# A change to a kernel

A Trainium2 kernel in raw Bass. Each change is traced through the code before it is run; then its result is given, and at the end why.

## The inputs

From the reference program:

~~~python
kernel_name = 'mk_perceiver_d1_seqx_r2_171e0f'
~~~

The reference program's inputs, by name, type and shape:

~~~text
x: float32 [16, 64, 512]
ctx_1024: float32 [16, 1601, 512]
L0_xattn_Wq: float32 [512, 512]
L0_xattn_Wk: float32 [512, 512]
L0_xattn_Wv: float32 [512, 512]
L0_xattn_Wp: float32 [512, 512]
L0_xattn_bp: float32 [512]
L0_attn_Wq: float32 [512, 512]
L0_attn_bq: float32 [512]
L0_attn_Wk: float32 [512, 512]
L0_attn_bk: float32 [512]
L0_attn_Wv: float32 [512, 512]
L0_attn_bv: float32 [512]
L0_attn_Wo: float32 [512, 512]
L0_attn_bo: float32 [512]
L0_ffn_W_fc: float32 [2048, 512]
L0_ffn_W_proj: float32 [512, 2048]
~~~

## The kernel

This version passes the check below. Parts that the changes do not touch are left out, as marked.

~~~python
import numpy as np
import concourse.bass as bass
from concourse import mybir
from contextlib import ExitStack
F32 = mybir.dt.float32
F32R = mybir.dt.float32r
ALU = mybir.AluOpType
ACT = mybir.ActivationFunctionType
AX = mybir.AxisListType
B, N, M, D = 16, 64, 1601, 512
H, DH = 16, 32
FF = 2048
P = 128
DC = D // P
MP = M + M % 2
TOK = B * N
TT = TOK // P
JT = -(-M // P)
# ... lines 19 to 21 left out
KC = -(-MP // KW)
KWL = MP - (KC - 1) * KW
NBLK = H * DH // P
HB = P // DH
HQ = HB * N
# ... lines 27 to 41 left out
SQ = 32
ROW_N = 9
LAST_SUM = 7
PIECES = ((0, 4), (4, 8), (8, JT))
SUMS = JT - 1
LAST_V = (3, 6, 9, VT - 1)
AHEAD_OUT = 4
ROWS_AHEAD, BIASED = 3, 5
# ... lines 50 to 58 left out
    at = place(unit) - RING
    if at in (KEYS, -1):
# ... lines 61 to 66 left out
        mem, spikes = 0.0, 0
# ... lines 68 to 81 left out
def three_passes(pe, out, left, right):
    for c in range(DC):
        for n, (a, b) in enumerate(((0, 0), (1, 0), (0, 1))):
            mm = pe.matmul(out, left(a, c), right(b, c),
                           start=(c == 0 and n == 0), stop=(c == DC - 1 and n == 2))
    return mm
def reached(eng, sem, count):
    if isinstance(count, int) and count <= 0:
        return
    eng.wait_ge(sem, count)
# ... lines 92 to 96 left out
class Context:
    def __init__(self, nc, ctx):
        self.raw = ctx.enter_context(nc.sbuf_tensor("y_raw", [P, DC * MP], F32))
        self.parts = ctx.enter_context(nc.sbuf_tensor("y_parts", [P, 2, DC, MP], F32R))
        self.keep = ctx.enter_context(nc.sbuf_tensor("w_keep", [P, 2, DC, D], F32R))
        raw = self.raw
        parts = self.parts[:].rearrange("p s c m -> p s (c m)")
        self.rows = raw[:, 0:DC * TOK]
# ... lines 105 to 112 left out
        at = BY_QUARTER[t // TILES] + t % TILES * P
        return self.parts[:, s, c, at:at + P]
    def quarter(self, q):
        at, w = kchunk(q)
        return self.raw[:, DC * at:DC * (at + w)].rearrange("p (c m) -> p c m", c=DC)
    def part(self, s, q):
        at, w = kchunk(q)
        return self.parts[:, s, :, at:at + w]
class Shared:
    def __init__(self, nc, ctx, context):
        sb = lambda n, s, d=F32: ctx.enter_context(nc.sbuf_tensor(n, s, d))
        sem = lambda n: ctx.enter_context(nc.semaphore(n))
# ... lines 125 to 128 left out
        self.context = context
# ... lines 130 to 133 left out
def prologue(nc, x, yT, wq, wk, q_dram, sh, ident, ones, s_ps):
    ctx = ExitStack()
    with ctx:
        sb = lambda n, s, d=F32: ctx.enter_context(nc.sbuf_tensor(n, s, d))
        sem = lambda n: ctx.enter_context(nc.semaphore(n))
        HALF = TT // 2
# ... lines 140 to 145 left out
        xnT = sb("p_xnT", [P, 2, DC, TOK], F32R)
# ... lines 147 to 151 left out
        t_ps = [ctx.enter_context(nc.psum_tensor(f"p_t{i}", [P, 512], F32)) for i in range(4)]
# ... lines 153 to 162 left out
        def _(sp):
            def rows(n):
# ... lines 165 to 175 left out
            for n in range(NQ - 1):
                half, i = half_of(n)
# ... lines 178 to 188 left out
        def _(dve):
            def norm(half):
                tiles = range(half * HALF, (half + 1) * HALF)
                at = slice(half * HALF, (half + 1) * HALF)
                step = half * (2 * HALF + 5)
# ... lines 194 to 273 left out
        def _(pe):
            def turn(half):
                for t in range(half * HALF, (half + 1) * HALF):
# ... lines 277 to 279 left out
                    for c in range(DC):
                        mm = pe.transpose(t_ps[t % 4][:, c * P:(c + 1) * P], xs[:, t, c * P:(c + 1) * P], ident[:])
                    mm.then_inc(turned, 1)
            def product(n, c, a, b, start=False, stop=False):
                half, i = half_of(n)
                return pe.matmul(q_bank[n % 4], wq_s[:, a, c, i * P:(i + 1) * P],
                                 xnT[:, b, c, half * HT:(half + 1) * HT], start=start, stop=stop)
            def first_queries(units):
# ... lines 288 to 297 left out
                for n in units:
                    for c in range(DC):
                        mm = product(n, c, 0, 1, stop=(c == DC - 1))
                    mm.then_inc(sh.q_ps, 1)
            def queries(units):
                for n in units:
                    half, i = half_of(n)
# ... lines 305 to 316 left out
def cross_attention(nc, x, yT, y_left, v_left, q_dram, o_dram, wv, wp, bp, awq, sh, ident, ones, s_ps):
    ctx = ExitStack()
    with ctx:
        sb = lambda n, s, d=F32: ctx.enter_context(nc.sbuf_tensor(n, s, d))
        sem = lambda n: ctx.enter_context(nc.semaphore(n))
# ... lines 322 to 325 left out
        with ExitStack() as first:
            first.enter_context(nc.sbuf_tensor("first_blocks", [P, NBLK - 1, JT, HQ], F32))
# ... lines 328 to 355 left out
        def bank(unit):
# ... lines 357 to 369 left out
        def stored(q):
# ... lines 371 to 378 left out
        def _(sp):
            def load(batch, q):
# ... lines 381 to 435 left out
        def _(pool):
            def totals(b, i, tiles=JT):
                done, at = len(PIECES) * (NBLK * b + i), SUMS * (NBLK * b + i)
                acc = fold[:, i, :]
# ... lines 440 to 455 left out
            for t in range(BIASED):
                if t == ROWS_AHEAD:
                    pool.wait_ge(x_late, 16)
                rows = y.w_raw if t < ROWS_AHEAD else x_rows
                pool.tensor_tensor(rows[:, t, :], rows[:, t, :], y.w_raw[:, ROWS_AHEAD, :], ALU.add)
        @block.scalar
        def _(act):
            def key(b, i, c):
# ... lines 464 to 466 left out
                unit = KC * i + c
# ... lines 468 to 602 left out
        def _(dve):
# ... lines 604 to 611 left out
            def wide(i):
# ... lines 613 to 631 left out
            def row_of_peaks(b, i):
                block = NBLK * b + i
                step = ROW_N * block
                first = slice(0, SQ)
# ... lines 636 to 655 left out
            def subtract(b, i):
# ... lines 657 to 743 left out
        def _(pe):
# ... lines 745 to 749 left out
            def keys(b, i, c):
                at, w = kchunk(c)
                unit = KC * i + c
# ... lines 753 to 772 left out
            def scores(b, i, h):
# ... lines 774 to 779 left out
                for t in range(a, z):
                    for g in range(HB):
                        rows = slice(g * DH, (g + 1) * DH)
                        for side in range(2):
                            at = t * P + side * N
                            mm = pe.matmul(s_ps[side * N:(side + 1) * N, g, (t - a) * N:(t - a + 1) * N],
# ... lines 786 to 789 left out
            def weigh(b, i, at=small_ps, summed=JT):
# ... lines 791 to 801 left out
                for g in range(HB):
                    mm = pe.matmul(at[g * DH:(g + 1) * DH, N:2 * N], ones[:, 0:DH], fold[:, i, g * N:(g + 1) * N],
                                   start=True, stop=(summed == JT))
                for t in range(summed, JT):
                    m = jtile(t)
                    for g in range(HB):
                        mm = pe.matmul(at[g * DH:(g + 1) * DH, N:2 * N], ones[0:m, 0:DH],
                                       prob[0:m, i, t, g * N:(g + 1) * N], start=False, stop=(t == JT - 1))
                mm.then_inc(pv_ok, 1)
# ... lines 811 to 889 left out
class OutputAndNorm:
    HALF = TT // 2
    def __init__(self, nc, ctx, tag, x, xnT, rows, ident, product, turn, there=0, biased_rows=None):
        sb = lambda n, s, d=F32: ctx.enter_context(nc.sbuf_tensor(f"{tag}_{n}", s, d))
        sem = lambda n: ctx.enter_context(nc.semaphore(f"{tag}_{n}"))
        self.x, self.xnT, self.ident = x, xnT, ident
# ... lines 896 to 898 left out
        self.biased, self.added, self.step, self.var_ok, self.root_ok = (
            sem("biased"), sem("added"), sem("step"), sem("var"), sem("root"))
        self.xn_ok, self.full, self.turned, self.hi_ok, self.lo_ok = (
            sem("xn_ok"), sem("full"), sem("turned"), sem("hi_ok"), sem("lo_ok"))
# ... lines 903 to 906 left out
    def pe_turn(self, pe, tiles):
        for t in tiles:
            pe.wait_ge(self.xn_ok, t + 1)
            if t >= 4:
                pe.wait_ge(self.lo_ok, t - 3)
            for c in range(DC):
                mm = pe.transpose(self.turn[t][:, c * P:(c + 1) * P], self.xn[:, t, c * P:(c + 1) * P],
                                  self.ident[:])
            mm.then_inc(self.turned, 1)
    def act_root(self, act, half):
        at = slice(half * self.HALF, (half + 1) * self.HALF)
        act.wait_ge(self.var_ok, half + 1)
        act.activation(self.ve[:, 1, at], self.ve[:, 0, at], ACT.Sqrt).then_inc(self.root_ok, 1)
    def act_high(self, act, tiles):
        for t in tiles:
            act.wait_ge(self.turned, t + 1)
            act.activation(self.xnT[:, 0, :, t * P:(t + 1) * P],
                           self.turn[t].rearrange("p (c q) -> p c q", c=DC), ACT.Copy).then_inc(self.hi_ok, 1)
    def dve_low(self, dve, tiles):
        for t in tiles:
            dve.wait_ge(self.hi_ok, t + 1)
            dve.tensor_tensor(self.xnT[:, 1, :, t * P:(t + 1) * P],
                              self.turn[t].rearrange("p (c q) -> p c q", c=DC),
                              self.xnT[:, 0, :, t * P:(t + 1) * P].bitcast(F32), ALU.subtract).then_inc(self.lo_ok, 1)
    def dve_add(self, dve, tiles):
        x = self.x
        for t in tiles:
# ... lines 934 to 936 left out
            else:
                reached(dve, self.biased, t + 1 - BIASED)
                row = self.biased_rows[:, t, :] if t < ROWS_AHEAD else self.xn[:, t, :]
            reached(dve, self.full, t + 1 - self.there)
            dve.tensor_tensor(x[:, t, :], self.product[t], row, ALU.add).then_inc(self.added, 1)
            dve.wait_ge(self.added, t + 1)
            dve.bn_stats(self.stats[:, t, :], x[:, t, :]).then_inc(self.step, 1)
            self.n += 1
    def dve_norm(self, dve, half):
        mv, ve, step = self.mv, self.ve, self.step
        tiles = range(half * self.HALF, (half + 1) * self.HALF)
        at = slice(half * self.HALF, (half + 1) * self.HALF)
        dve.wait_ge(step, self.n)
        for t in tiles:
            dve.bn_aggr(mv[:, t, :], self.stats[:, t, :]).then_inc(step, 1)
            self.n += 1
        dve.wait_ge(step, self.n)
        dve.tensor_scalar_add(ve[:, 0, at], mv[:, at, 1], EPS).then_inc(self.var_ok, 1)
        dve.wait_ge(self.root_ok, half + 1)
        dve.reciprocal(ve[:, 2, at], ve[:, 1, at]).then_inc(step, 1)
        self.n += 1
        for out, a, b in ((3, 2, 2), (4, 3, 0)):
            dve.wait_ge(step, self.n)
            dve.tensor_tensor(ve[:, out, at], ve[:, a, at], ve[:, b, at], ALU.mult).then_inc(step, 1)
            self.n += 1
        dve.wait_ge(step, self.n)
        dve.tensor_scalar(ve[:, 3, at], ve[:, 4, at], -0.5, 1.5, ALU.mult, ALU.add).then_inc(step, 1)
        self.n += 1
        dve.wait_ge(step, self.n)
        dve.tensor_tensor(ve[:, 4, at], ve[:, 2, at], ve[:, 3, at], ALU.mult).then_inc(step, 1)
        self.n += 1
        dve.wait_ge(step, self.n)
        for t in tiles:
            dve.tensor_scalar(self.xn[:, t, :], self.x[:, t, :], mv[:, t, 0:1], ve[:, 4, t:t + 1],
                              ALU.subtract, ALU.mult).then_inc(self.xn_ok, 1)
def attention_and_feed_forward(nc, x, attn_w, attn_b, wo, bo, alibi, w_ffn, context, x_sb, xnT, ident, out, s_ps):
# ... lines 973 to 992 stand in the diff
        sb = lambda n, s, d=F32: ctx.enter_context(nc.sbuf_tensor(n, s, d))
        sem = lambda n: ctx.enter_context(nc.semaphore(n))
        bv_sb, b_col = sb("bv_sb", [P, D]), sb("b_col", [P, 2, NBLK])
        small = sb("sa_small", [P, CHAIN, 3, H])
        t_bank = ctx.enter_context(nc.psum_tensor("t_bank", [P, 512], F32))[:]
        o_banks = ctx.enter_context(nc.psum_tensor("o_banks", [P, 2, 512], F32))
        ring = ctx.enter_context(nc.psum_tensor("ring_bank", [P, 512], F32))[:]
        wide = [s_ps[:, n, :] for n in range(4)]
        o_bank = [o_banks[:, n, :] for n in range(2)]
        o_ps = o_banks[:, :, 0:4 * N].rearrange("p a (b i q) -> p a b i q", b=2, i=2)
        co = OutputAndNorm(nc, ctx, "co", x_sb, xnT, context.rows, ident, wide + [ring] + wide[1:], [t_bank] + o_bank + wide[:1] + [t_bank] + o_bank + [ring], AHEAD_OUT,
                           context.w_raw)
        so = OutputAndNorm(nc, ctx, "so", x_sb, xnT, context.rows, ident,
                           [ring] * HALF + [t_bank, ring, t_bank, o_bank[0]], wide + wide)
        with ExitStack() as attn:
            sa = lambda n, s, d=F32: attn.enter_context(nc.sbuf_tensor(n, s, d))
            qT, kT = sa("qT", [P, NBLK, TOK]), sa("kT", [P, NBLK, TOK])
            al_sb = sa("al_sb", [P, 4, 4 * N])
            w_qk = sa("aw_raw", [P, 2, DC, D])
# ... lines 1012 to 1018 stand in the diff
        v_sb = context.rows.rearrange("p (t d) -> p t d", t=TT)
        v_sw = w_qk[:].rearrange("p a c e -> p (a c) e")
# ... lines 1021 to 1029 stand in the diff
                                                        sem("v_full"), sem("v_out"))
        wo_in, wo_hi, wo_lo, al_in = sem("wo_in"), sem("wo_hi"), sem("wo_lo"), sem("al_in")
        sw_in = [sem(f"sa_sw_in{n}") for n in range(TT // 2)]
        s_full, s_out, max_ok, sub_ok, exp_ok = sem("sa_s_full"), sem("sa_s_out"), sem("sa_max"), sem("sa_sub"), sem("sa_exp")
        sum_ok, rec_ok, pr_ok = sem("sa_sum"), sem("sa_rec"), sem("sa_pr")
        turned, pT_ok, pv_ok, o_hi, o_lo = (sem("sa_turned"), sem("sa_pT"), sem("sa_pv"), sem("sa_o_hi"), sem("sa_o_lo"))
# ... lines 1036 to 1044 stand in the diff
        def turn_bank(t, n):
            bank = t_bank if t < 5 else wide[2 * ((t - 5) % 2) + n]
            return bank.rearrange("p (j b q) -> p j b q", j=4, b=2)
        def qk_unit(u):
            return u // 8, u // 4 % 2, u % 4
        def qk_bank(u):
# ... lines 1051 to 1077 stand in the diff
                at = slice(2 * pair, 2 * pair + 2)
                sp.wait_ge(v_out, 2 * pair + 2)
                sp.dma_start(v_sw[0:N, at, :], v_sb[N:P, at, :]).then_inc(sw_in[pair], 16)
                sp.dma_start(v_sw[N:P, at, :], v_sb[0:N, at, :]).then_inc(sw_in[pair], 16)
            sp.dma_start(bo_row, bo.rearrange("(a d) -> a d", a=1).broadcast_to((P, D))).then_inc(bo_in, 16)
            sp.dma_start(w_raw[1], attn_w[1].rearrange("(c p) e -> p c e", p=P)).then_inc(aw_in[1], 16)
            for n, b in enumerate(attn_b[:2]):
                sp.dma_start(b_col[:, n, :], b).then_inc(b_in, 16)
            sp.dma_start(bv_sb[:], attn_b[2].rearrange("(a d) -> a d", a=1).broadcast_to((P, D))).then_inc(bv_in, 16)
            sp.dma_start(al_sb[:].rearrange("p g k -> p (g k)"), alibi.broadcast_to((P, H * N))).then_inc(al_in, 16)
            sp.wait_ge(co.biased, TT - BIASED)
            sp.wait_ge(co.added, ROWS_AHEAD)
            sp.dma_start(w_raw[2], attn_w[2].rearrange("(c p) e -> p c e", p=P)).then_inc(aw_in[2], 16)
            sp.wait_ge(aw_lo, 2)
            sp.dma_start(context.w_raw, wo.rearrange("(c p) e -> p c e", p=P)).then_inc(wo_in, 16)
# ... lines 1093 to 1102 stand in the diff
            sp.wait_ge(stored, 16 * TT)
        @block.gpsimd
        def _(pool):
            def subtract(t):
                k = t % CHAIN
                pool.wait_ge(max_ok, t + 1)
                pool.tensor_tensor(sc[:, k], sc[:, k], small[:, k, 0, :].unsqueeze(2).broadcast_to((P, H, N)),
                                   ALU.subtract).then_inc(sub_ok, 1)
            def divide(t):
                k = t % CHAIN
                pool.wait_ge(rec_ok, t + 1)
                pool.tensor_tensor(sc[:, k], sc[:, k], small[:, k, 2, :].unsqueeze(2).broadcast_to((P, H, N)),
                                   ALU.mult).then_inc(pr_ok, 1)
            for t in range(BIASED, TT):
                pool.tensor_tensor(co.xn[:, t, :], co.xn[:, t, :], bp_row, ALU.add).then_inc(co.biased, 1)
            pool.wait_ge(bo_in, 16)
            for t in range(TT):
                pool.wait_ge(co.xn_ok, t + 1)
                pool.tensor_tensor(x_sb[:, t, :], x_sb[:, t, :], bo_row, ALU.add).then_inc(so.biased, 1)
            subtract(0)
            subtract(1)
            divide(0)
            subtract(2)
            divide(1)
            divide(2)
            subtract(3)
            divide(3)
            subtract(4)
            subtract(5)
            divide(4)
            divide(5)
            subtract(6)
# ... lines 1135 to 1144 stand in the diff
                act.wait_ge(aw_in[n], 16)
                act.activation(w_s[n][:, 0], w_raw[n], ACT.Copy).then_inc(aw_hi, 1)
            def qk(u):
                half, n, i = qk_unit(u)
                act.wait_ge(qk_full, u + 1)
                act.activation((qT, kT)[n][:, i, half * 512:(half + 1) * 512], qk_bank(u), ACT.Identity,
# ... lines 1151 to 1154 left out
            def copy(t, n):
                if n == 0:
                    reached(act, pv_ok, t - 1)
                act.wait_ge(turned, 2 * t + n + 1)
                act.activation(pT[:, t % 2, 4 * n:4 * n + 4], turn_bank(t, n), ACT.Copy).then_inc(pT_ok, 1)
            def high(t):
                act.wait_ge(pv_ok, t + 1)
                for a in range(2):
# ... lines 1163 to 1179 stand in the diff
            act.wait_ge(co.full, TT - AHEAD_OUT)
            attention_weights(1)
            act.wait_ge(b_in, 32)
            for u in range(4):
                qk(u)
            co.act_high(act, range(HALF, TT))
# ... lines 1186 to 1189 left out
            act.activation(context.keep[:, 0], context.w_raw, ACT.Copy).then_inc(wo_hi, 1)
# ... lines 1191 to 1228 left out
            weights(0)
            high(6)
            weights(1)
            copy(7, 0)
            copy(7, 1)
            so.act_root(act, 0)
            high(7)
            weights(2)
            so.act_high(act, range(HALF))
            so.act_root(act, 1)
            for n in range(ALL + 1):
# ... lines 1240 to 1263 stand in the diff
                dve.wait_ge(aw_hi, n)
                dve.tensor_tensor(w_s[n][:, 1], w_raw[n], w_s[n][:, 0].bitcast(F32), ALU.subtract).then_inc(aw_lo, 1)
            def value(t):
                dve.wait_ge(v_full, t + 1)
                dve.tensor_tensor(v_sb[:, t, :], v_bank(t), bv_sb[:], ALU.add).then_inc(v_out, 1)
            def soft(t):
# ... lines 1270 to 1273 left out
                elif t == CHAIN - 1:
                    dve.wait_ge(so.biased, TT)
                dve.scalar_tensor_tensor(sc[:, k].rearrange("p (g i) n -> p g (i n)", g=4), s_ps[:, :, 0:4 * N],
                                         SCALE, al_sb[:], ALU.mult, ALU.add).then_inc(s_out, 1)
                dve.wait_ge(s_out, t + 1)
                dve.tensor_reduce(small[:, k, 0, :], sc[:, k], AX.X, ALU.max).then_inc(max_ok, 1)
            def normal(t):
                k = t % CHAIN
                dve.wait_ge(exp_ok, t + 1)
                dve.tensor_reduce(small[:, k, 1, :], sc[:, k], AX.X, ALU.add).then_inc(sum_ok, 1)
                dve.wait_ge(sum_ok, t + 1)
                dve.reciprocal(small[:, k, 2, :], small[:, k, 1, :]).then_inc(rec_ok, 1)
            def low(t):
                dve.wait_ge(o_hi, t + 1)
                for a in range(2):
# ... lines 1289 to 1326 stand in the diff
            co.dve_add(dve, range(HALF, TT))
            co.dve_norm(dve, 1)
            attention_weights(1)
            co.dve_low(dve, range(HALF, TT))
# ... lines 1331 to 1338 left out
            dve.tensor_tensor(context.keep[:, 1], context.w_raw, context.keep[:, 0].bitcast(F32),
                              ALU.subtract).then_inc(wo_lo, 1)
# ... lines 1341 to 1363 left out
            so.dve_add(dve, range(0, 1))
            low(4)
            so.dve_add(dve, range(1, 2))
            normal(7)
            low(5)
            so.dve_add(dve, range(2, 3))
            low(6)
            so.dve_add(dve, range(3, 4))
            so.dve_norm(dve, 0)
            so.dve_add(dve, range(4, 5))
            low(7)
            so.dve_add(dve, range(5, 6))
# ... lines 1376 to 1430 stand in the diff
                for t in tiles:
                    if t > AHEAD_OUT:
                        pe.wait_ge(co.added, t - AHEAD_OUT + 1)
                    co.pe_product(pe, t, context.attended, context.keep)
            def qk(u):
                half, n, i = qk_unit(u)
                reached(pe, aw_lo, n)
                pe.wait_ge(co.lo_ok, HALF * (half + 1))
                if u == 0:
                    pass
                elif u < 4:
                    pe.wait_ge(co.added, HALF + u + 1)
                elif u < 8:
                    pe.wait_ge(qk_out, u - 3)
                elif u < 10:
                    pe.wait_ge(v_out, u - 7)
                elif u > 10:
# ... lines 1448 to 1450 left out
                three_passes(pe, qk_bank(u), lambda a, c: w_s[n][:, a, c, i * P:(i + 1) * P],
                             lambda a, c: xnT[:, a, c, half * 512:(half + 1) * 512]).then_inc(qk_full, 1)
            def value(t):
                pe.wait_ge(aw_lo, 2)
                if t < 2:
                    pe.wait_ge(co.lo_ok, TT)
                elif t == 2:
# ... lines 1458 to 1460 left out
                three_passes(pe, v_bank(t), lambda a, c: xnT[:, a, c, t * P:(t + 1) * P],
                             lambda a, c: w_s[2][:, a, c, :]).then_inc(v_full, 1)
            def scores(t):
                if t % HALF == 0:
                    pe.wait_ge(qk_out, 8 * (t // HALF + 1))
                reached(pe, s_out, t)
                for i in range(4):
                    for g in range(4):
                        rows = slice(g * DH, (g + 1) * DH)
                        for b in range(2):
                            at = slice(t * P + b * N, t * P + (b + 1) * N)
                            mm = pe.matmul(s_ps[b * N:(b + 1) * N, g, i * N:(i + 1) * N], qT[rows, i, at],
                                           kT[rows, i, at], start=True, stop=True)
                mm.then_inc(s_full, 1)
            def transposes(t, n):
# ... lines 1476 to 1481 left out
                elif t < 7:
# ... lines 1483 to 1485 left out
                bank = turn_bank(t, n)
                for j in range(4):
                    mm = pe.transpose(bank[:, j].rearrange("p b q -> p (b q)"),
                                      sc[:, t % CHAIN, 2 * (4 * n + j):2 * (4 * n + j + 1)].rearrange(
                                          "p h n -> p (h n)"), ident[:])
                mm.then_inc(turned, 1)
            def weigh(t):
# ... lines 1493 to 1495 left out
                reached(pe, o_lo, t)
                for pair in range(2):
                    for b in range(2):
                        for a in range(2):
                            rows, i = slice(a * N, (a + 1) * N), 2 * pair + a
                            for g in range(4):
                                v = v_sb if a == b else v_sw
                                mm = pe.matmul(o_ps[g * DH:(g + 1) * DH, a, b, pair, :],
                                               v[rows, t, (4 * i + g) * DH:(4 * i + g + 1) * DH],
                                               pT[rows, t % 2, 2 * g + pair, b, :], start=True, stop=True)
                mm.then_inc(pv_ok, 1)
            def self_out(t):
# ... lines 1508 to 1511 left out
                elif t < 4:
                    pe.wait_ge(so.added, t)
                elif t == 4:
                    pe.wait_ge(pT_ok, 10)
                elif t < 7:
# ... lines 1517 to 1552 stand in the diff
            for u in range(4):
                qk(u)
            co.pe_turn(pe, range(HALF, TT))
# ... lines 1556 to 1608 left out
            self_out(4)
            weigh(7)
            self_out(5)
# ... lines 1612 to 1628 stand in the diff
    with ctx:
        sb = lambda n, s, d=F32: ctx.enter_context(nc.sbuf_tensor(n, s, d))
        ident, ones = sb("ident", [P, P]), sb("ones", [P, P])
        context = Context(nc, ctx)
        s_ps = ctx.enter_context(nc.psum_tensor("s_ps", [P, HB, 512], F32))
        with ExitStack() as first:
            sh = Shared(nc, first, context)
            prologue(nc, x, yT, xwq, xwk, q_dram, sh, ident, ones, s_ps)
            cross_attention(nc, x, yT, y_left, v_left, q_dram, o_dram, xwv, xwp, xbp, awq, sh, ident, ones, s_ps)
        x_sb = sb("x_sb", [P, TT, D])
        xnT = sb("xnT", [P, 2, DC, TOK], F32R)
        attention_and_feed_forward(nc, x, (awq, awk, awv), (abq, abk, abv), awo, abo, alibi, w_ffn, context, x_sb,
                                   xnT, ident, out, s_ps)
def kernel(x, ctx_1024, L0_xattn_Wq, L0_xattn_Wk, L0_xattn_Wv, L0_xattn_Wp, L0_xattn_bp, L0_attn_Wq, L0_attn_bq,
# ... lines 1643 to 1645 left out
    y = np.zeros((B, D, MP), np.float32)
# ... lines 1647 to 1652 left out
    fc = np.asarray(L0_ffn_W_fc).reshape(FF // P, P, DC, P).transpose(0, 3, 2, 1).reshape(FF // P, P, D)
    proj = np.asarray(L0_ffn_W_proj).T.reshape(FF // P, P, D)
# ... lines 1655 to 1661 left out
    arrays = {
        "x": np.asarray(x).reshape(TOK, D), "yT": np.concatenate(quarters, axis=2), "y_left": left,
# ... lines 1664 to 1680 left out
~~~

## The check

Each version is built for the chip and then run in the instruction-level simulator with its race detector on. The run must end, and the outputs must be finite and agree with the reference within bounds. A version can fail by a data race, a semaphore race, a deadlock, NaN or inf, wrong values, a read of memory that it has not written, or a refusal by the build. The simulator fills memory that was never written with NaN and refuses most reads of bytes that still belong to an earlier tile.

## Change 1, to the kernel above

~~~diff
--- before.py
+++ after.py
@@ -973,20 +973,23 @@
     CHAIN = 3
     FB = FF // P
     STEPS, BETA = 5, 0.9
-    GROUPS = [range(0, 4), range(4, 6), range(6, 8)]
-    LAST_TILES = GROUPS[-1]
-    BANKS = [(0, 1, 2, 3), (0, 1), (2, 3)]
-    ALL = len(GROUPS) * FB
     LEVELS = spike_levels(STEPS, BETA)
     OPS = STEPS + 1
-    PER_BLOCK = 2
-    RAW, WIDE, OWN, HELD, AS, HS, HB = 3, 6, 5, 13, 2, 3, 4
-    MISSING = FB - HELD
-    LOADS = FB + MISSING * (len(GROUPS) - 1)
-    LEAD = 3
+    RAW, WS, PS, AS, HS, HB = 3, 4, 9, 2, 3, 4
+    AGAIN = FB - PS
+    LOADS = FB + AGAIN
+    EARLY_UNITS = [(0, 0), (1, 0), (2, 0), (3, 0), (0, 1), (1, 1), (2, 1), (3, 1)]
+    HIDDEN = EARLY_UNITS + [(f, half) for f in range(WS, FB) for half in range(2)]
+    UNIT = {unit: n for n, unit in enumerate(HIDDEN)}
+    ALL = len(HIDDEN)
+    KEPT = FB - HS
+    SPLIT_LATE = [UNIT[f, 1] for f in range(KEPT, FB)]
+    SPLITS = [n for n in range(ALL) if n not in SPLIT_LATE] + SPLIT_LATE
+    LATE_ORDER = [*range(AGAIN, FB), *range(AGAIN)]
+    LAST_W = D // 2
     HALF = OutputAndNorm.HALF
-    AHEAD, LAG = 3, 3
-    EARLY = 1
+    EARLY, LEAD = 1, 3
+    OWN = 10
     QK = 2 * NBLK * 2
     ctx = ExitStack()
     with ctx:
@@ -1012,7 +1015,7 @@
             sc = sa("sa_chain", [P, CHAIN, H, N])
         f_raw = sb("f_raw", [P, RAW, 2 * D])
         h_s = sb("f_h", [P, HS, 2, 512], F32R)
-        w_own = sb("f_w", [P, OWN, 2, 2 * D], F32R)
+        h_own = sb("f_h_late", [P, OWN, 2, D], F32R)
         bias_rows = sc[:, CHAIN - 1].rearrange("p h n -> p (h n)")
         bp_row, bo_row = context.w_raw[:, ROWS_AHEAD, :], bias_rows[:, D:2 * D]
         w_raw, w_s = [w_qk[:, 0], w_qk[:, 1], context.w_raw], context.w_side
@@ -1021,9 +1024,12 @@
         pT = context.w_raw.rearrange("p c e -> p (c e)").rearrange("p (k j b n) -> p k j b n", k=2, j=H // 2, b=2)
         att = xnT
         relu, sq = context.w_raw[:, 0:2], context.w_raw[:, 2:4]
-        y_sb = context.rows.rearrange("p (t d) -> p t d", t=TT)
-        acc = y_sb[:, len(GROUPS[0]):]
+        rows = context.rows.rearrange("p (s w) -> p s w", w=D)
+        acc = rows[:, TT - 1, :]
+        wide_slots = context.parts[:].rearrange("p s c m -> p s (c m)")
+        keep_slots = context.keep[:].rearrange("p s c e -> p s (c e)")
         y_ps, h_ps = wide, [o_bank[1], ring, t_bank, o_bank[0]]
+        late_ps = h_ps
         bo_in, b_in, bv_in = sem("bo_in"), sem("b_in"), sem("bv_in")
         aw_in = {n: sem(f"aw_in{n}") for n in (1, 2)}
         aw_hi, aw_lo, qk_full, qk_out, v_full, v_out = (sem("aw_hi"), sem("aw_lo"), sem("qk_full"), sem("qk_out"),
@@ -1036,9 +1042,8 @@
         w_in = [sem(f"f_w_in{n}") for n in range(RAW)]
         w_hi, w_lo, h_full, relu_ok, sq_ok, h_hi, h_lo = (sem("f_w_hi"), sem("f_w_lo"), sem("f_h_full"), sem("f_relu"),
                                                           sem("f_sq"), sem("f_h_hi"), sem("f_h_lo"))
-        y_part, y_out, spike, done, stored = (sem("f_y_part"), sem("f_y_out"), sem("f_spike"), sem("f_done"),
-                                              sem("f_stored"))
-        last_first, y_tile = sem("f_last_first"), sem("f_y_tile")
+        y_part, y_done, spike, done, stored = (sem("f_y_part"), sem("f_y_done"), sem("f_spike"), sem("f_done"),
+                                               sem("f_stored"))
         block = ctx.enter_context(nc.Block())
         def att_tile(a, c, t):
             return att[:, a, c, t * P:(t + 1) * P]
@@ -1051,27 +1056,31 @@
             return wide[u % 4] if u < 8 else t_bank if u == 9 else ring
         def v_bank(t):
             return t_bank if t == 1 else ring
-        def load_of(n):
-            return n % FB + MISSING * (n // FB)
-        def last_use(load):
-            return load - HELD + (FB - MISSING) * ((load - HELD) // MISSING)
-        def place_of(load):
-            slot = load % HELD
-            if slot < WIDE:
-                return context.parts[:].rearrange("p s c m -> p s (c m)")[:, :, slot * 2 * D:(slot + 1) * 2 * D]
-            if slot < WIDE + OWN:
-                return w_own[:, slot - WIDE]
-            at = (slot - WIDE - OWN) * 2 * D
-            return context.keep[:].rearrange("p s c e -> p s (c e)")[:, :, at:at + 2 * D]
-        def tokens(n):
-            tiles = GROUPS[n // FB]
-            return slice(tiles[0] * P, (tiles[-1] + 1) * P), len(tiles) * P
-        def h_place(n):
-            w = tokens(n)[1]
-            at = w * (n // HS % 2) if n // FB == len(GROUPS) - 1 else 0
-            return h_s[:, n % HS, :, at:at + w]
-        def h_before(n):
-            return n - HS if n < ALL - FB + HS else n - 2 * HS
+        def wide_slot(n):
+            return wide_slots[:, :, n * D:(n + 1) * D]
+        def hidden_weights(f):
+            return wide_slot(2 * (f % WS))
+        def out_weights(f):
+            n = f % PS
+            if n <= WS:
+                return wide_slot(2 * n + (n < WS))
+            return keep_slots[:, :, (n - WS - 1) * D:(n - WS) * D]
+        def weights_again(f):
+            return xnT.rearrange("p s c t -> p s (c t)")[:, :, f * D:(f + 1) * D]
+        def h_place(f, half):
+            if half == 0 or f >= KEPT:
+                return h_s[:, f % HS]
+            if f < OWN:
+                return h_own[:, f]
+            return wide_slot(f - OWN + 2 * WS + 1)
+        def squares(n):
+            return rows[:, SPLIT_LATE.index(n), :] if n in SPLIT_LATE else sq[:, n % AS]
+        def parts_of(n):
+            return SPLITS.index(n) + 1
+        def both(f):
+            return f < WS
+        def split_of(f, second):
+            return 2 * f + 1 + (second or both(f))
         @block.sync
         def _(sp):
             def swapped(pair):
@@ -1093,10 +1102,17 @@
             for pair in range(TT // 2):
                 swapped(pair)
             sp.wait_ge(s_full, TT)
-            for n in range(LOADS):
-                if n >= RAW:
-                    sp.wait_ge(w_lo, n - RAW + 1)
-                sp.dma_start(f_raw[:, n % RAW, :], w_ffn[n % FB]).then_inc(w_in[n % RAW], 16)
+            def room(n):
+                if n >= FB + RAW:
+                    sp.wait_ge(w_lo, 2 * FB + n - FB - RAW + 1)
+                elif n >= RAW:
+                    sp.wait_ge(w_lo, split_of(n - RAW, True))
+            for n in range(FB):
+                room(n)
+                sp.dma_start(f_raw[:, n % RAW, :], w_ffn[n]).then_inc(w_in[n % RAW], 16)
+            for n in range(FB, LOADS):
+                room(n)
+                sp.dma_start(f_raw[:, n % RAW, 0:D], w_ffn[n - FB][:, D:2 * D]).then_inc(w_in[n % RAW], 16)
             for t in range(TT):
                 sp.wait_ge(done, t + 1)
                 sp.dma_start(out[t * P:(t + 1) * P, :], x_sb[:, t, :]).then_inc(stored, 16)
@@ -1135,10 +1151,17 @@
             divide(6)
             subtract(7)
             divide(7)
-            for n in range(LOADS):
-                w = place_of(n)
-                pool.wait_ge(w_hi, n + 1)
-                pool.tensor_tensor(w[:, 1], f_raw[:, n % RAW, :], w[:, 0].bitcast(F32), ALU.subtract).then_inc(w_lo, 1)
+            def weights_low(w, n, at, count, step):
+                pool.wait_ge(w_hi, count)
+                pool.tensor_tensor(w[:, 1], f_raw[:, n % RAW, at], w[:, 0].bitcast(F32), ALU.subtract).then_inc(w_lo, step)
+            for f in range(FB):
+                if both(f):
+                    weights_low(wide_slots[:, :, 2 * f * D:2 * (f + 1) * D], f, slice(0, 2 * D), split_of(f, True), 2)
+                else:
+                    weights_low(hidden_weights(f), f, slice(0, D), split_of(f, False), 1)
+                    weights_low(out_weights(f), f, slice(D, 2 * D), split_of(f, True), 1)
+            for f in range(AGAIN):
+                weights_low(weights_again(f), FB + f, slice(0, D), 2 * FB + f + 1, 1)
         @block.scalar
         def _(act):
             def attention_weights(n):
@@ -1163,17 +1186,28 @@
                     dst = att[:, 0, a::2, t * P:(t + 1) * P].rearrange("p i (b q) -> p b i q", b=2)
                     ins = act.activation(dst, o_ps[:, a], ACT.Copy)
                 ins.then_inc(o_hi, 1)
-            def weights(n):
-                w = place_of(n)
+            def weights_high(w, n, at, step):
                 act.wait_ge(w_in[n % RAW], 16 * (n // RAW + 1))
-                if n >= HELD:
-                    act.wait_ge(y_part, last_use(n) + 1)
-                act.activation(w[:, 0], f_raw[:, n % RAW, :], ACT.Copy).then_inc(w_hi, 1)
+                act.activation(w[:, 0], f_raw[:, n % RAW, at], ACT.Copy).then_inc(w_hi, step)
+            def weights(f):
+                if both(f):
+                    weights_high(wide_slots[:, :, 2 * f * D:2 * (f + 1) * D], f, slice(0, 2 * D), 2)
+                    return
+                act.wait_ge(h_full, UNIT[f - WS, 1] + 1)
+                weights_high(hidden_weights(f), f, slice(0, D), 1)
+                if f >= PS:
+                    act.wait_ge(y_part, f - PS + 1)
+                weights_high(out_weights(f), f, slice(D, 2 * D), 1)
             def hidden_high(n):
-                w = tokens(n)[1]
+                f, half = HIDDEN[n]
                 act.wait_ge(sq_ok, n + 1)
-                reached(act, y_part, h_before(n) + 1)
-                act.activation(h_place(n)[:, 0], sq[:, n % AS, 0:w], ACT.Copy).then_inc(h_hi, 1)
+                if n == SPLIT_LATE[-1]:
+                    act.wait_ge(y_done, HALF)
+                elif n in SPLIT_LATE:
+                    act.wait_ge(y_part, f + 1)
+                elif half == 0 and f >= HS:
+                    act.wait_ge(y_part, f - HS + 1)
+                act.activation(h_place(f, half)[:, 0], squares(n), ACT.Copy).then_inc(h_hi, 1)
             co.act_root(act, 0)
             co.act_high(act, range(HALF))
             co.act_root(act, 1)
@@ -1240,24 +1274,24 @@
                 if n == EARLY:
                     so.act_high(act, range(HALF, TT))
                 if n < ALL:
-                    w = tokens(n)[1]
                     act.wait_ge(h_full, n + 1)
                     if n >= AS:
                         act.wait_ge(sq_ok, n - AS + 1)
-                    act.activation(relu[:, n % AS, 0:w], h_ps[n % HB][:, 0:w], ACT.Relu).then_inc(relu_ok, 1)
-                if n >= 1:
+                    act.activation(relu[:, n % AS], h_ps[n % HB], ACT.Relu).then_inc(relu_ok, 1)
+                if n >= 1 and n - 1 not in SPLIT_LATE:
                     hidden_high(n - 1)
-                if n == FB + AHEAD - 1:
-                    for t, k in zip(GROUPS[0], BANKS[0]):
-                        if t == GROUPS[0][-1]:
-                            act.wait_ge(y_part, FB)
-                        else:
-                            act.wait_ge(y_tile, t + 1)
-                        act.activation(y_sb[:, t, :], y_ps[k], ACT.Copy).then_inc(y_out, 1)
-                if n + LEAD < FB:
-                    weights(n + LEAD)
-                elif n < ALL and n >= FB and n % FB in range(FB // 2, FB // 2 + MISSING):
-                    weights(FB + MISSING * (n // FB - 1) + n % FB - FB // 2)
+                if n == 0:
+                    weights(WS - 1)
+                elif n < ALL and HIDDEN[n][1] == 1:
+                    f = HIDDEN[n][0]
+                    if f < LEAD:
+                        weights(f + WS)
+                    elif f + LEAD < FB and f > LEAD:
+                        weights(f + LEAD)
+            for f in range(AGAIN):
+                if f < HS:
+                    hidden_high(SPLIT_LATE[f])
+                weights_high(weights_again(f), FB + f, slice(0, D), 1)
         @block.vector
         def _(dve):
             def attention_weights(n):
@@ -1289,38 +1323,36 @@
                     dst = att[:, :, a::2, t * P:(t + 1) * P].rearrange("p s i (b q) -> p s b i q", b=2)
                     ins = dve.tensor_tensor(dst[:, 1], o_ps[:, a], dst[:, 0].bitcast(F32), ALU.subtract)
                 ins.then_inc(o_lo, 1)
-            def neuron(t, k, y, total):
-                if k == 0:
-                    return dve.tensor_scalar(total, y, LEVELS[0], None, ALU.is_gt)
-                if k == STEPS:
-                    return dve.scalar_tensor_tensor(x_sb[:, t, :], total, 1.0 / STEPS, x_sb[:, t, :],
-                                                    ALU.mult, ALU.add)
-                return dve.scalar_tensor_tensor(total, y, LEVELS[k], total, ALU.is_gt, ALU.add)
-            def spikes(q):
-                t, k = q // OPS, q % OPS
-                if q:
-                    dve.wait_ge(spike, q)
-                if k == 0 and t < len(GROUPS[0]):
-                    dve.wait_ge(y_out, t + 1)
-                if k == 0 and t == GROUPS[1][0]:
-                    dve.wait_ge(y_part, 2 * FB)
-                y = y_sb[:, t, :] if t < len(GROUPS[0]) else y_ps[BANKS[1][t - GROUPS[1][0]]]
-                neuron(t, k, y, acc[:, 0, :]).then_inc(spike, 1)
-                if k == OPS - 1:
-                    dve.wait_ge(spike, q + 1)
-                    dve.sem_inc(done, 1)
+            def spikes(t, sums, at=slice(0, D)):
+                for k in range(OPS):
+                    if k == 0:
+                        dve.wait_ge(y_done, sums)
+                    if count[0]:
+                        dve.wait_ge(spike, count[0])
+                    y = (y_ps + late_ps)[t]
+                    if k == 0:
+                        mm = dve.tensor_scalar(acc[:, at], y[:, at], LEVELS[0], None, ALU.is_gt)
+                    elif k == STEPS:
+                        mm = dve.scalar_tensor_tensor(x_sb[:, t, at], acc[:, at], 1.0 / STEPS, x_sb[:, t, at],
+                                                      ALU.mult, ALU.add)
+                    else:
+                        mm = dve.scalar_tensor_tensor(acc[:, at], y[:, at], LEVELS[k], acc[:, at], ALU.is_gt, ALU.add)
+                    mm.then_inc(spike, 1)
+                    count[0] += 1
+            def finished():
+                dve.wait_ge(spike, count[0])
+                dve.sem_inc(done, 1)
+            count = [0]
             def square(n):
-                w = tokens(n)[1]
                 dve.wait_ge(relu_ok, n + 1)
-                if n >= AS:
-                    dve.wait_ge(h_lo, n - AS + 1)
-                dve.scalar_tensor_tensor(sq[:, n % AS, 0:w], h_ps[n % HB][:, 0:w], 0.0, relu[:, n % AS, 0:w],
+                if n >= AS and n not in SPLIT_LATE:
+                    dve.wait_ge(h_lo, parts_of(n - AS))
+                dve.scalar_tensor_tensor(squares(n), h_ps[n % HB], 0.0, relu[:, n % AS],
                                          ALU.max, ALU.mult).then_inc(sq_ok, 1)
             def hidden_low(n):
-                w = tokens(n)[1]
-                dve.wait_ge(h_hi, n + 1)
-                dve.tensor_tensor(h_place(n)[:, 1], sq[:, n % AS, 0:w], h_place(n)[:, 0].bitcast(F32),
-                                  ALU.subtract).then_inc(h_lo, 1)
+                place = h_place(*HIDDEN[n])
+                dve.wait_ge(h_hi, parts_of(n))
+                dve.tensor_tensor(place[:, 1], squares(n), place[:, 0].bitcast(F32), ALU.subtract).then_inc(h_lo, 1)
             co.dve_add(dve, range(HALF))
             co.dve_norm(dve, 0)
             co.dve_low(dve, range(HALF))
@@ -1376,55 +1408,21 @@
             so.dve_low(dve, range(HALF))
             so.dve_add(dve, range(6, TT))
             so.dve_norm(dve, 1)
-            q = 0
             for n in range(ALL + 1):
-                end = q
-                if n < ALL and n % FB >= AHEAD:
-                    end = max(q, min(q + PER_BLOCK, OPS * GROUPS[n // FB][0]))
                 if n == EARLY:
                     so.dve_low(dve, range(HALF, TT))
                 if n < ALL:
                     square(n)
-                if q < end:
-                    spikes(q)
-                    q += 1
-                if n >= 1:
+                if n >= 1 and n - 1 not in SPLIT_LATE:
                     hidden_low(n - 1)
-                for q in range(q, end):
-                    spikes(q)
-                q = max(q, end)
-            for q in range(q, OPS * LAST_TILES[0]):
-                spikes(q)
-            first = OPS * LAST_TILES[0]
-            op = [0, 0]
-            sent = [0]
-            def last(j):
-                k = op[j]
-                if k == 0:
-                    dve.wait_ge(*((last_first, 1), (y_part, ALL))[j])
-                else:
-                    dve.wait_ge(spike, first + before[j] + 1)
-                neuron(LAST_TILES[j], k, y_ps[BANKS[-1][j]], acc[:, 1 + j, :]).then_inc(spike, 1)
-                before[j] = sent[0]
-                sent[0] += 1
-                op[j] += 1
-            before = [0, 0]
-            last(0)
-            last(0)
-            last(0)
-            last(0)
-            last(1)
-            last(0)
-            last(1)
-            last(0)
-            last(1)
-            dve.wait_ge(spike, first + before[0] + 1)
-            dve.sem_inc(done, 1)
-            last(1)
-            last(1)
-            last(1)
-            dve.wait_ge(spike, first + before[1] + 1)
-            dve.sem_inc(done, 1)
+            for n in SPLIT_LATE:
+                hidden_low(n)
+            for t in range(TT - 1):
+                spikes(t, t + 1)
+                finished()
+            spikes(TT - 1, TT, slice(0, LAST_W))
+            spikes(TT - 1, TT + 1, slice(LAST_W, D))
+            finished()
         @block.tensor
         def _(pe):
             def cross_out(tiles):
@@ -1517,36 +1515,45 @@
                     pe.wait_ge(so.added, t - 1)
                 so.pe_product(pe, t, att_tile, context.keep)
             def hidden(n):
-                at, w = tokens(n)
-                pe.wait_ge(w_lo, load_of(n) + 1)
+                f, half = HIDDEN[n]
+                at = slice(half * HALF * P, (half + 1) * HALF * P)
+                pe.wait_ge(w_lo, split_of(f, False))
                 if n >= HB:
                     pe.wait_ge(sq_ok, n - HB + 1)
                 elif n >= 1:
                     pe.wait_ge(so.added, TT - HB + n + 1)
-                if n == 0 or n == FB:
-                    pe.wait_ge(so.lo_ok, TT if n else HALF)
-                fc = place_of(load_of(n)).rearrange("p s (m c f) -> p s m c f", m=2, c=DC)
-                three_passes(pe, h_ps[n % HB][:, 0:w], lambda a, c: fc[:, a, 0, c, :],
+                if f == 0:
+                    pe.wait_ge(so.lo_ok, HALF * (half + 1))
+                fc = hidden_weights(f).rearrange("p s (c f) -> p s c f", c=DC)
+                three_passes(pe, h_ps[n % HB], lambda a, c: fc[:, a, c, :],
                              lambda a, c: xnT[:, a, c, at]).then_inc(h_full, 1)
-            def project(n, banks):
-                group, f = n // FB, n % FB
-                pe.wait_ge(h_lo, n + 1)
-                if n == 0:
+            def project(f):
+                pe.wait_ge(h_lo, parts_of(UNIT[f, 0]))
+                pe.wait_ge(w_lo, split_of(f, True))
+                if f == 0:
                     pe.wait_ge(so.lo_ok, TT)
-                if f == 0 and group:
-                    pe.wait_ge(y_out, banks[-1] + 1)
-                for bank in banks:
-                    k = BANKS[group].index(bank)
+                for k in range(HALF):
                     for m, (a, b) in enumerate(((0, 0), (1, 0), (0, 1))):
-                        mm = pe.matmul(y_ps[bank], h_place(n)[:, a, k * P:(k + 1) * P],
-                                       place_of(load_of(n))[:, b, D:2 * D],
+                        mm = pe.matmul(y_ps[k], h_place(f, 0)[:, a, k * P:(k + 1) * P], out_weights(f)[:, b, :],
                                        start=(f == 0 and m == 0), stop=(f == FB - 1 and m == 2))
-                    if bank == BANKS[group][-1]:
+                    if f == FB - 1:
+                        mm.then_inc(y_done, 1)
+                    elif k == HALF - 1:
                         mm.then_inc(y_part, 1)
-                    elif n == FB - 1:
-                        mm.then_inc(y_tile, 1)
-                    elif n == ALL - 1:
-                        mm.then_inc(last_first, 1)
+            def project_late(t, at=slice(0, D)):
+                k = t - HALF
+                for n, f in enumerate(LATE_ORDER):
+                    if t == HALF and n == 0:
+                        pe.wait_ge(h_lo, ALL - len(SPLIT_LATE))
+                    if t == HALF and f >= KEPT:
+                        pe.wait_ge(h_lo, parts_of(UNIT[f, 1]))
+                    if t == HALF and f < AGAIN:
+                        pe.wait_ge(w_lo, 2 * FB + f + 1)
+                    w = weights_again(f) if f < AGAIN else out_weights(f)
+                    for m, (a, b) in enumerate(((0, 0), (1, 0), (0, 1))):
+                        mm = pe.matmul(late_ps[k][:, at], h_place(f, 1)[:, a, k * P:(k + 1) * P], w[:, b, at],
+                                       start=(n == 0 and m == 0), stop=(n == FB - 1 and m == 2))
+                mm.then_inc(y_done, 1)
             cross_out(range(AHEAD_OUT, TT - 1))
             co.pe_turn(pe, range(HALF))
             cross_out(range(TT - 1, TT))
@@ -1612,17 +1619,20 @@
             so.pe_turn(pe, range(HALF))
             self_out(6)
             self_out(7)
-            for n in range(ALL + AHEAD + LAG):
-                if n < ALL:
-                    hidden(n)
+            for n in range(ALL):
+                hidden(n)
                 if n == EARLY:
                     so.pe_turn(pe, range(HALF, TT))
-                if AHEAD <= n < ALL - FB + AHEAD:
-                    project(n - AHEAD, BANKS[(n - AHEAD) // FB])
-                elif ALL - FB + AHEAD <= n < ALL + AHEAD:
-                    project(n - AHEAD, BANKS[-1][:1])
-                if n >= ALL - FB + AHEAD + LAG:
-                    project(n - AHEAD - LAG, BANKS[-1][1:])
+                f, half = HIDDEN[n]
+                if half == 1 and f < LEAD:
+                    project(f)
+                elif half == 1 and f > LEAD:
+                    project(f - 1)
+            project(FB - 1)
+            for t in range(HALF, TT - 1):
+                project_late(t)
+            project_late(TT - 1, slice(0, LAST_W))
+            project_late(TT - 1, slice(LAST_W, D))
 def perceiver(nc, x, yT, y_left, xwq, xwk, xwv, xwp, xbp, awq, abq, awk, abk, awv, abv, awo, abo, w_ffn, alibi,
               out, v_left, q_dram, o_dram):
     ctx = ExitStack()
~~~

### Trace

1. Hunks in order.
- Constants: FB=16, HALF=4, WS=4, PS=9, HS=3, AGAIN=7, LOADS=23, ALL=32, KEPT=13, OWN=10, LAST_W=256. Units 0-3 are (f,0), 4-7 are (f,1), then n=2f+half. SPLIT_LATE=[27,29,31].
- `w_own` becomes `h_own` [P,10,2,512].
- `rows`, `acc=rows[7]`, `wide_slots`, `keep_slots`, `late_ps = h_ps`.
- Semaphore `y_done` replaces `y_out`, `last_first`, `y_tile`.
- New placement helpers and counters `parts_of`, `split_of`.
- SP: 16 full loads, 7 half loads, `room`.
- Pool: `weights_low` on `w_hi`/`w_lo`.
- ACT: `weights`, `hidden_high`, loop order, tail writing into `xnT`.
- DVE: `spikes` reads PSUM directly, `square`, `hidden_low`, tail.
- PE: `hidden`, `project`, `project_late`, with the last tile in two column halves.

2. Space and bounds. `h_own` is 10·2·512·4=40960 B and `w_own` was 5·2·1024·4=40960 B, so SBUF use is unchanged. `wide_slots` has 4·1602=6408 columns. Hidden weights use slots 0,2,4,6. Out weights use 1,3,5,7,8 for n=0..4 and keep slots 0..3 for n=5..8 (2048 columns). Late h for f=10..12 uses slots 9,10,11, ending at 6144 ≤ 6408. `weights_again` ends at 3584 ≤ 4096. All slots are disjoint and in range.

3. Loads. Is `f_raw[n%3]` overwritten early? `room(3)` waits `w_lo`≥2, `room(10)` ≥16, `room(16..18)` ≥28,30,32, `room(19)` ≥33, `room(22)` ≥36. Each value is the last Pool read of load n−3, and that read waited on `w_hi`. One DMA is in flight per `w_in` slot, so `16 * (n // RAW + 1)` is exact.

4. Weight counts. For f<4 one instruction adds 2, and every wait for those f is even (`split_of`=2f+2). For f≥4 the counts are 2f+1 and 2f+2. The Trainium skill, "Trainium Kernel Development and Optimization", lists compute increments as 1; whether a step of 2 is refused it does not say, so this stays an open build risk. `xnT.rearrange` is called on the tensor without `[:]`, a second unknown of the builder. Neither is used for the verdict.
ACT order: weights 0,1,2 before the loop, 3 at n=0, 4,5,6 at n=4,5,6, none at n=7, 7 at n=9, up to 15 at n=25. This matches Pool's order f=0..15.

5. Weight reuse. `weights(4)` waits `h_full`≥5, the end of unit (0,1), the last reader of slot 0. `weights(15)` waits `h_full`≥24 and `y_part`≥7, which is project(6), the reader of out slot 6. `weights(5)` writes `keep`, which `self_out(7)` read. It waits `h_full`≥6. The Trainium skill, "TensorE: Matmul & The Clock Gate", states that matmuls start and finish in program order, so `self_out(7)` is complete by then. In the tail, ACT has passed `h_full`≥32 at relu(31) before `weights_again` overwrites `xnT`, so unit 31 has finished reading it.

6. Hidden parts. `h_hi` order is 0..26, 28, 30, then 27, 29, 31, giving parts_of(28)=28, (30)=29, (27)=30, (29)=31, (31)=32. DVE's `hidden_low` follows the same order. `square(2)` waits `h_lo`≥1, `square(28)` ≥27, `square(30)` ≥28: each is the last reader of that `sq` slot. Units 27, 29, 31 write `rows[0..2]`, after `relu_ok`, hence after every earlier PE reader of those rows. `h_s[f%3]`: f=3 waits `y_part`≥1, f=15 waits ≥13, unit 27 waits ≥14, unit 29 waits ≥15, unit 31 waits `y_done`≥4. `y_part` reaches 15 from f=0..14, so all these values occur.

7. Is there a cycle? ACT at n=4 waits `y_part`≥1 in `hidden_high(3)`. project(0) follows hidden(4) and needs `h_lo`≥1, `w_lo`≥2 and `so.lo_ok`≥8. DVE supplies the first and third at n=1, from ACT work at n≤1. hidden(8) needs `w_lo`≥9 from `weights(4)` at n=4. project(14) follows hidden(31) and needs `h_lo`≥28; project(15) needs 29 and `w_lo`≥32. None of these depend on the ACT tail. `project_late(4)` needs `h_lo` 30..32 and `w_lo` 33..39, which the tail gives once `y_done`≥4. DVE runs the three late `hidden_low` before any `spikes`. Every wait can be met.

8. First writes into `late_ps`. Banks 0..2 were last read by units 28, 29, 30. `pe.wait_ge(h_lo, ALL - len(SPLIT_LATE))` =29 follows `h_hi`=29, which follows `sq_ok`≥31. Bank 3 was read by unit 31; `h_lo`≥32, waited inside `project_late(4)`, follows `sq_ok`≥32. `y_ps` against `so.turn` is closed by `pe.wait_ge(so.lo_ok, TT)`.

9. `spikes` against PE writes. `y_done` reaches 1..4 from project(15), banks `wide[0..3]`; 5, 6, 7 from t=4,5,6; 8 from `project_late(TT - 1, slice(0, LAST_W))`; 9 from the second half. For t=0..6, DVE reads a bank that PE has finished and never writes again, and PE works in another bank.
For t=7, both halves use `late_ps[3]` = `o_bank[0]`, which is 512 fp32 = 2 KiB, one bank, on all 128 partitions. `spikes(TT - 1, TT, slice(0, LAST_W))` waits only `y_done`≥8, then reads columns 0:256 in five instructions (k=0..4). Directly after the increment to 8, PE issues 48 matmuls into columns 256:512 of the same bank. Does anything hold either side? All waits in `project_late` are guarded by `t == HALF`, so PE waits on nothing, and DVE waits for 9 only in its second call. The Trainium skill, "PSUM — Partial Sum Buffer", states that two engines on one bank and quadrant collide even at disjoint columns, and that guards must go by bank. The removed `last(j)` code kept its two tiles in separate banks, `BANKS[-1]` = (2, 3). The new split leaves PE writes and DVE reads of one bank unordered.

10. Values. The second half's `start` clears only written-bits, so the first half's sums stay readable. Each group sums all 16 blocks, with `start` at n=0. `acc` is written at k=0 before it is read, and every step after the first waits on `spike`. Stores wait on `done`, which reaches 8.

11. Weighing. Space, counts, slot reuse and progress all close on printed lines. The two builder questions of step 4 are only possible refusals. The missing order in step 9 is present on every schedule, since no semaphore links the DVE reads of columns 0:256 with the PE writes of columns 256:512 in `o_bank[0]`. The forecast is a failure by a PSUM bank conflict on the last tile.

Verdict before the run: it fails with a data race (chance of passing: 14 in 100).

### Result

The version failed with a data race.

~~~text
PsumBankConflict: PSUM bank conflict (core 0): DVE READ(o_banks) and the earlier PE WRITE(o_banks) both use PSUM bank 5, partitions 0-31, and nothing orders them: the earlier instruction is PE instruction #17840 and engine DVE is only synchronized with PE instructions through #17820.
Prior Instruction I-8993 :  PE Matmult out=[dt.float32@o_banks_set+256:[[1024, 128], [1, 256]]] in=[dt.float32r@y_parts_set+4352:[[12816, 128], [1, 256]], dt.float32r@f_h_set+1920:[[3072, 128], [1, 128]]] start_tensor_calc=False stop_tensor_calc=False tile_size=(128, 128) tile_position=(0, 0) 
Current Instruction I-6847 : DVE TensorScalarPtr wait:S[f_spike]>=42 out=[dt.float32@y_raw_set+3584:[[6408, 128], [1, 256]]] in=[dt.float32@o_banks_set:[[1024, 128], [1, 256]], 0.2441942809699397] op0=AluOpType.is_gt reverse0=False op1=AluOpType.bypass reverse1=False apply_transpose=False is_tensor_scalar_addr=False is_scalar_tensor_tensor=False is_tensor_tensor_scan=False negate_second_output=False  update:S[f_spike]++1
~~~

## Trying a fix

Step 9 found it: bank 5 is `late_ps[3]`, or `o_bank[0]`. The DVE read waiting `f_spike`>=42 is k=0 of tile 7. PE #17820 ends the first half, and #17840 is the second half's twentieth matmul. The halves need separate banks; `y_ps[0]` is free after tile 0.

~~~diff
--- before.py
+++ after.py
@@ -1082,4 +1082,6 @@
         def split_of(f, second):
             return 2 * f + 1 + (second or both(f))
+        def sum_bank(t, at):
+            return y_ps[0] if at.start else (y_ps + late_ps)[t]
         @block.sync
         def _(sp):
@@ -1330,5 +1332,5 @@
                     if count[0]:
                         dve.wait_ge(spike, count[0])
-                    y = (y_ps + late_ps)[t]
+                    y = sum_bank(t, at)
                     if k == 0:
                         mm = dve.tensor_scalar(acc[:, at], y[:, at], LEVELS[0], None, ALU.is_gt)
@@ -1543,4 +1545,6 @@
             def project_late(t, at=slice(0, D)):
                 k = t - HALF
+                if at.start:
+                    pe.wait_ge(spike, OPS)
                 for n, f in enumerate(LATE_ORDER):
                     if t == HALF and n == 0:
@@ -1552,5 +1556,5 @@
                     w = weights_again(f) if f < AGAIN else out_weights(f)
                     for m, (a, b) in enumerate(((0, 0), (1, 0), (0, 1))):
-                        mm = pe.matmul(late_ps[k][:, at], h_place(f, 1)[:, a, k * P:(k + 1) * P], w[:, b, at],
+                        mm = pe.matmul(sum_bank(t, at)[:, at], h_place(f, 1)[:, a, k * P:(k + 1) * P], w[:, b, at],
                                        start=(n == 0 and m == 0), stop=(n == FB - 1 and m == 2))
                 mm.then_inc(y_done, 1)
~~~

The second half now accumulates in `wide[0]`, while DVE reads the first half in `o_bank[0]`. `spike`>=6 follows all five reads of tile 0, and those need only `y_done`>=1, which project(15) gives, so the new wait closes no cycle. Later `spike` increments are chained behind the counted ones. `y_done` still ends at 9 and no space is added. The remaining risk is a fault in the last store or in values, which the conflict hid. Chance of passing: 91 in 100.

The patched version passed the check.

The run confirms that separate banks and the wait on `spike` satisfy the check; the patched version was not run on a chip. The patch cures the fault and keeps the column split and its overlap. One "only" in the forecast is false: before `spikes(0, 1)`, DVE also runs `hidden_low(31)`, whose `h_hi` count needs `y_done`≥4. project(15) supplies that too, so no cycle follows.

## Why change 1 failed

The rule is the one that step 9 cites from the Trainium skill, "PSUM — Partial Sum Buffer": two engines on one bank and quadrant collide even at disjoint columns. Before the change, the last two tiles had separate banks, `BANKS[-1]` = (2, 3).

A chip would be harmed too (not run): the page cited in step 9 reports status 1004 and mostly wrong data for colliding reads.

The trace in hindsight. Step 9 decided it. The result settles both doubts of step 4: the build accepted the increments of 2 on `w_hi`/`w_lo` and `xnT.rearrange` without `[:]`, since the version ran in the simulator; that settles nothing about the chip. The patched version leaves the counts and slots of steps 2 to 8 as they were, and it passes.

To carry over. When a matmul output is split by columns so that DVE or ACT can start on the first part, check which PSUM bank each part lies in. Parts in one bank and quadrant need separate banks or quadrants, or an order between the reads of the first part and the PE writes of the next: the reader waits for all those writes, or PE waits for the reads before it writes on. A borrowed bank must be ordered after its earlier readers.
